# First hand-synchronised kernel for layernorm, 16-head causal attention and a SiLU-gated FFN, with float32r hi/lo splits and a software pipeline over 16 quads

A Trainium2 kernel in raw Bass, reviewed for correctness before it was run.

## The reference

~~~python
import numpy as np
import jax
import jax.numpy as jnp
def _softmax(x, axis=-1):
    return jax.nn.softmax(x, axis=axis)
def _gelu(x):
    return jax.nn.gelu(x, approximate=True)
def _silu(x):
    return jax.nn.silu(x)
def _sigmoid(x):
    return jax.nn.sigmoid(x)
def _layernorm(x, axis=-1, eps=1e-05):
    m = jnp.mean(x, axis=axis, keepdims=True)
    v = jnp.var(x, axis=axis, keepdims=True)
    return (x - m) / jnp.sqrt(v + eps)
def _scatter_add(tgt, idx, src, axis=0):
    return tgt.at[idx].add(src)
def _segment_sum(src, seg, n):
    return jax.ops.segment_sum(src, seg, n)
kernel_name = 'mk_recurrent_d1_jaxref_r8_dbb3de'
def setup_inputs(seed: int=0):
    np.random.seed(seed)
    _w = jnp.asarray
    def _L0_attn_setup():
        import jax, jax.numpy as jnp
        import numpy as np
        D_MODEL, NUM_HEADS, D_HEAD, SEQ, BATCH = (128, 16, 64, 512, 1)
        key = jax.random.key(seed)
        ks = jax.random.split(key, 5)
        scale = 1.0 / np.sqrt(D_MODEL)
        x = jax.random.normal(ks[0], (BATCH, SEQ, D_MODEL), dtype=jnp.float32)
        W_K = jax.random.normal(ks[1], (NUM_HEADS, D_HEAD, D_MODEL), dtype=jnp.float32) * scale
        W_Q = jax.random.normal(ks[2], (NUM_HEADS, D_HEAD, D_MODEL), dtype=jnp.float32) * scale
        W_V = jax.random.normal(ks[3], (NUM_HEADS, D_HEAD, D_MODEL), dtype=jnp.float32) * scale
        W_O = jax.random.normal(ks[4], (D_MODEL, NUM_HEADS * D_HEAD), dtype=jnp.float32) * scale
        return {'x': x, 'W_K': W_K, 'W_Q': W_Q, 'W_V': W_V, 'W_O': W_O}
    _L0_attn_in = _L0_attn_setup()
    def _L0_ffn_setup():
        import jax, jax.numpy as jnp
        import numpy as np
        HIDDEN = 128
        INTER = 512
        key = jax.random.key(seed)
        k1, k2, k3, k4, k5 = jax.random.split(key, 5)
        hidden_states = jax.random.normal(k1, (4, 256, HIDDEN), dtype=jnp.float32)
        W1 = jax.random.normal(k2, (HIDDEN, INTER), dtype=jnp.float32) * (1.0 / np.sqrt(HIDDEN))
        b1 = jax.random.normal(k3, (INTER,), dtype=jnp.float32) * 0.02
        W2 = jax.random.normal(k4, (INTER, HIDDEN), dtype=jnp.float32) * (1.0 / np.sqrt(INTER))
        b2 = jax.random.normal(k5, (HIDDEN,), dtype=jnp.float32) * 0.02
        return {'hidden_states': hidden_states, 'W1': W1, 'b1': b1, 'W2': W2, 'b2': b2}
    _L0_ffn_in = _L0_ffn_setup()
    _d = {'L0_attn_x': _L0_attn_in['x'], 'L0_attn_W_K': _L0_attn_in['W_K'], 'L0_attn_W_Q': _L0_attn_in['W_Q'], 'L0_attn_W_V': _L0_attn_in['W_V'], 'L0_attn_W_O': _L0_attn_in['W_O'], 'L0_ffn_W1': _L0_ffn_in['W1'], 'L0_ffn_b1': _L0_ffn_in['b1'], 'L0_ffn_W2': _L0_ffn_in['W2'], 'L0_ffn_b2': _L0_ffn_in['b2']}
    _x0 = _d['L0_attn_x']
    _d['L0_attn_x'] = jax.random.normal(jax.random.fold_in(jax.random.key(seed), 1), (4, 1024, 128), dtype=_x0.dtype)
    del _x0
    return _d
def reference(L0_attn_x, L0_attn_W_K, L0_attn_W_Q, L0_attn_W_V, L0_attn_W_O, L0_ffn_W1, L0_ffn_b1, L0_ffn_W2, L0_ffn_b2):
    def _L0_attn_ref(x, W_K, W_Q, W_V, W_O):
        import jax, jax.numpy as jnp
        import numpy as np
        D_MODEL, NUM_HEADS, D_HEAD, SEQ, BATCH = (128, 16, 64, 512, 1)
        B, S, D = x.shape
        d_head = W_K.shape[1]
        k = jnp.einsum('ihd,bpd->biph', W_K, x)
        q = jnp.einsum('ihd,bpd->biph', W_Q, x)
        v = jnp.einsum('ihd,bpd->biph', W_V, x)
        scores = jnp.einsum('biph,biqh->biqp', k, q)
        mask = jnp.tril(jnp.ones((S, S), dtype=x.dtype))
        scores_masked = jnp.tril(scores) - 10000000000.0 * (1.0 - mask)
        attn = jax.nn.softmax(scores_masked / np.sqrt(d_head), axis=-1)
        z = jnp.einsum('biph,biqp->biqh', v, attn)
        z_flat = jnp.transpose(z, (0, 2, 1, 3)).reshape(B, S, -1)
        out = jnp.einsum('df,bqf->bqd', W_O, z_flat)
        return out
    def _L0_ffn_ref(hidden_states, W1, b1, W2, b2):
        import jax, jax.numpy as jnp
        import numpy as np
        HIDDEN = 128
        INTER = 512
        h = jax.nn.relu(jnp.einsum('bsh,hi->bsi', hidden_states, W1) + b1)
        return jnp.einsum('bsi,ih->bsh', h, W2) + b2
    x = L0_attn_x
    xn = _layernorm(x, axis=-1)
    s = _L0_attn_ref(xn, L0_attn_W_K, L0_attn_W_Q, L0_attn_W_V, L0_attn_W_O)
    g = _silu(_L0_ffn_ref(xn, L0_ffn_W1, L0_ffn_b1, L0_ffn_W2, L0_ffn_b2))
    x = x + s * g
    return x
_drawn_inputs = setup_inputs
def setup_inputs(seed=0):
    import zlib
    import numpy as np
    out = dict(_drawn_inputs(seed))
    spreads = {}
    factors = {'L0_ffn_b1': 8.0, 'L0_ffn_b2': 8.0}
    for name, (base, spread) in spreads.items():
        noise = np.random.default_rng([zlib.crc32(name.encode()), seed]).standard_normal(out[name].shape)
        drawn = base * np.exp(spread * noise) if base else spread * noise
        out[name] = jnp.asarray(drawn.astype(out[name].dtype))
    for name, factor in factors.items():
        out[name] = (out[name] * factor).astype(out[name].dtype)
    return out
~~~

## The kernel

A first version; none has passed the check yet.

The kernel normalises and transposes x once, stores the full, high and low parts in DRAM, and then walks 16 quads, each two head pairs of one batch. Scores use float32r matmuls on hi/lo splits, with the low half of K stacked under the high half, to stay near fp32 accuracy at float32r speed. Projections for the next head pair, the FFN for 256 tokens, the PV product of the previous unit and the output projection run in the gaps of the score/softmax/transpose loop. All engines are ordered by counting semaphores whose targets are computed from the turn number, with first and last turns peeled.

~~~python
from contextlib import ExitStack
import concourse.bass as bass
from concourse import mybir
from concourse.alu_op_type import AluOpType as ALU
F32 = mybir.dt.float32
F32R = mybir.dt.float32r
BF16 = mybir.dt.bfloat16
ACT = mybir.ActivationFunctionType
AX_X = mybir.AxisListType.X
P = 128
BANK = 512
MASKED = -1.0e10
EPS = 1e-5
class Tally:
    def __init__(self, lead, body, not_first=(), not_last=(), tail=()):
        self.lead, self.tail = list(lead), list(tail)
        self.first = [e for e in body if e not in not_first]
        self.body = list(body)
        self.last = [e for e in body if e not in not_last]
    def upto(self, turn, event):
        if turn.kind == "lead":
            return self.lead.index(event) + 1
        if turn.kind == "first":
            return len(self.lead) + self.first.index(event) + 1
        done = len(self.lead) + len(self.first)
        if turn.kind == "tail":
            return (done + (turn.it - 2) * len(self.body) + len(self.last)
                    + self.tail.index(event) + 1)
        events = self.last if turn.kind == "last" else self.body
        return (turn.it - 1) * len(self.body) + (done + events.index(event) + 1)
class Turn:
    def __init__(self, it, kind):
        self.it, self.kind = it, kind
def attention_gated_by_ffn(nc, x, x_t, wq_t, wk_t, wv_t, wo_t, w1, b1, w2, b2, out_t):
    TOKENS, D = x.shape
    HEADS_DIM = wq_t.shape[1]
    FF = w1.shape[1]
    DH = 64
    SEQ = 1024
    BATCHES = TOKENS // SEQ
    PAIRS = HEADS_DIM // P
    QUADS = BATCHES * PAIRS // 2
    PER_BATCH = QUADS // BATCHES
    TILES = TOKENS // P
    SEQ_TILES = SEQ // P
    FC = FF // P
    FT = TOKENS // QUADS
    SCALE = 1.0 / 8.0
    assert D == P and DH * 2 == P and SCALE == DH ** -0.5 and FC * FT == 2 * BANK
    M_BODY = [(0, "R"), (0, "W1a"), (0, "W1b"), (0, "O"), (1, "R"), (1, "V0"), (1, "V1"), (1, "O"),
              (2, "R"), (2, "W2"), (2, "O"), (3, "R"), (3, "V0"), (3, "V1"), (3, "O")]
    M_USES = Tally(["V0", "V1"], M_BODY, not_first=[(0, "R"), (0, "O")],
                   not_last=[(3, "V0"), (3, "V1")], tail=["R", "O"])
    with ExitStack() as ctx:
        def sb(name, shape, dt=F32):
            return ctx.enter_context(nc.sbuf_tensor(name, shape, dt))
        def psum(name, shape):
            return ctx.enter_context(nc.psum_tensor(name, shape, F32))
        def sem(name):
            return ctx.enter_context(nc.semaphore(name))
        xn_dram = nc.dram_tensor("xn_full", [P, TOKENS], F32, kind="Internal").ap()
        xn_hi_dram = nc.dram_tensor("xn_hi", [P, TOKENS], F32, kind="Internal").ap()
        xn_lo_dram = nc.dram_tensor("xn_lo", [P, TOKENS], F32, kind="Internal").ap()
        xn = [sb(f"xn{i}", [P, SEQ]) for i in (0, 1)]
        xh = [sb(f"xh{i}", [P, SEQ], F32R) for i in (0, 1)]
        xl = [sb(f"xl{i}", [P, SEQ], F32R) for i in (0, 1)]
        w_raw = [sb(f"w_raw{i}", [P, 3 * P]) for i in (0, 1)]
        w_hi = [sb(f"w_hi{i}", [P, 3 * P], F32R) for i in (0, 1)]
        w_lo = [sb(f"w_lo{i}", [P, 3 * P], F32R) for i in (0, 1)]
        wv = [sb(f"wv{i}", [P, P]) for i in (0, 1)]
        wo = [sb(f"wo{i}", [P, P]) for i in (0, 1)]
        q_hi = [sb(f"q_hi{i}", [P, 2, SEQ], F32R) for i in (0, 1)]
        q_lo = [sb(f"q_lo{i}", [P, 2, SEQ], F32R) for i in (0, 1)]
        k_st = [sb(f"k_st{i}", [P, 2, SEQ], F32R) for i in (0, 1)]
        v = [sb(f"v{i}", [P, SEQ_TILES, P]) for i in (0, 1)]
        prob = [sb(f"prob{i}", [P, SEQ]) for i in (0, 1)]
        prob_t = [sb("prob_t0", [P, 2, 4, BANK]), sb("prob_t1", [P, 2, 8, BANK])]
        neg_max = sb("neg_max", [P, 2, 8])
        row_sum = sb("row_sum", [P, 2, 8])
        recip = sb("recip", [P, 8])
        recip_wide = sb("recip_wide", [P, 8, DH])
        recip_t = sb("recip_t", [P, BANK])
        z = sb("z", [P, BANK])
        s_t = sb("s_t", [P, TOKENS])
        g_t = sb("g_t", [P, TOKENS])
        w1_raw = sb("w1_raw", [P, FF])
        w1_hi = sb("w1_hi", [P, FF], F32R)
        w1_lo = sb("w1_lo", [P, FF], F32R)
        w2_sb = sb("w2_sb", [P, FC, P])
        b1_sb = sb("b1_sb", [P, FC])
        b2_sb = sb("b2_sb", [P, 2])
        xf_hi = sb("xf_hi", [P, FT], F32R)
        xf_lo = sb("xf_lo", [P, FT], F32R)
        h_sb = sb("h_sb", [P, FC, FT])
        sig = sb("sig", [P, 2, FT])
        ident = sb("ident", [P, P])
        ident_b = sb("ident_b", [P, P], BF16)
        mask_b = sb("mask_b", [P, P], BF16)
        stats = sb("stats", [P, TILES, 6])
        mean_var = sb("mean_var", [P, TILES, 2])
        rstd = sb("rstd", [P, TILES])
        eps_sb = sb("eps_sb", [P, 1])
        x_nat = prob_t[1][:, :, :, :].rearrange("p h j q -> p (h j q)")[:, 0:TOKENS].rearrange(
            "p (t d) -> p t d", d=D)
        stage = prob_t[0][:, :, :, :].rearrange("p h j q -> p (h j) q")
        x_t_sb = prob_t[0][:, :, :, :].rearrange("p h j q -> p (h j q)")
        score = [psum(f"score{i}", [P, 2 * BANK]) for i in (0, 1)]
        turned = [psum(f"turned{i}", [P, BANK]) for i in (0, 1)]
        z_ps = psum("z_ps", [P, BANK])
        m_ps = psum("m_ps", [P, BANK])
        x_ps = [score[i][:, BANK:2 * BANK] for i in (0, 1)]
        x_in = [sem(f"x_in{b}") for b in range(BATCHES)]
        const_in = sem("const_in")
        const_ready = sem("const_ready")
        zeroed = sem("zeroed")
        s_zeroed = sem("s_zeroed")
        stats_done = sem("stats_done")
        var_ready = sem("var_ready")
        std_ready = sem("std_ready")
        rstd_ready = sem("rstd_ready")
        xn_ready = sem("xn_ready")
        xt_full = sem("xt_full")
        xt_hi_done = sem("xt_hi_done")
        xt_lo_done = sem("xt_lo_done")
        xn_out = [sem(f"xn_out{n}") for n in range(TILES // 4)]
        w1_hi_done = sem("w1_hi_done")
        w1_done = sem("w1_done")
        b2_done = sem("b2_done")
        set_in = [sem(f"set_in{i}") for i in (0, 1)]
        wo_in = [sem(f"wo_in{i}") for i in (0, 1)]
        xf_in = sem("xf_in")
        w_hi_done = sem("w_hi_done")
        w_lo_done = sem("w_lo_done")
        x_full = [sem(f"x_full{i}") for i in (0, 1)]
        x_hi = [sem(f"x_hi{i}") for i in (0, 1)]
        x_free = [sem(f"x_free{i}") for i in (0, 1)]
        scored = sem("scored")
        max_done = sem("max_done")
        exp_done = sem("exp_done")
        turn_full = [sem(f"turn_full{i}") for i in (0, 1)]
        turn_free = [sem(f"turn_free{i}") for i in (0, 1)]
        recip_chain = sem("recip_chain")
        recip_ready = sem("recip_ready")
        pv_done = sem("pv_done")
        recip_t_done = sem("recip_t_done")
        z_done = sem("z_done")
        m_full = sem("m_full")
        m_free = sem("m_free")
        gate_exp = sem("gate_exp")
        gate_chain = sem("gate_chain")
        xt_in = sem("xt_in")
        fin_chain = sem("fin_chain")
        fin_ready = sem("fin_ready")
        out_done = sem("out_done")
        SET_DMAS = 7 * 16
        block = ctx.enter_context(nc.Block())
        def coords(u, n):
            par, blk, il, h = u // 2, u % 2, n // 2, n % 2
            return par, blk, il, h, 4 * blk + il + 1
        def groups(u, n):
            _, blk, _, _, tiles = coords(u, n)
            if blk == 0:
                return [(n % 2, 0, tiles)]
            return [(0, 0, 4), (1, 4, tiles - 4)]
        TURNS_OF = [[sum(1 for n in range(8) for g in groups(u, n) if g[0] == i) for u in range(4)]
                    for i in (0, 1)]
        TURNS = sum(TURNS_OF[0])
        assert TURNS == sum(TURNS_OF[1])
        def turns_before(t, u, n, bank):
            k = sum(TURNS_OF[bank][:u]) + sum(1 for m in range(n) for g in groups(u, m) if g[0] == bank)
            return t.it * TURNS + k
        PREP = [("K", 0), ("K", 1), ("Q", 0, 0), ("Q", 1, 0), ("Q", 0, 1), ("Q", 1, 1)]
        def preps_before(t, u, s):
            return t.it * 6 + (3 + (u // 2) * 3 + s // 2)
        def step_no(t, u, n):
            return t.it * 32 + (u * 8 + n)
        def unit_no(t, u):
            return t.it * 4 + u
        def batch_of(quad):
            return quad // PER_BATCH
        def pair_of(quad, par):
            return (quad % PER_BATCH) * 2 + par
        def next_quad(t):
            return t.it + 1
        def run(engine, body):
            body(Turn(0, "first"))
            with engine.Fori(1, QUADS - 1) as it:
                body(Turn(it, "mid"))
            body(Turn(QUADS - 1, "last"))
        END = Turn(QUADS, "tail")
        @block.sync
        def _(sp):
            xv = x.rearrange("(t p) d -> p t d", p=P)
            def load_set(par, quad):
                tok = bass.ds(batch_of(quad) * SEQ, SEQ)
                col = bass.ds(pair_of(quad, par) * P, P)
                sp.dma_start(xh[par][:, :].bitcast(F32), xn_hi_dram[:, tok]).then_inc(set_in[par], 16)
                sp.dma_start(xl[par][:, :].bitcast(F32), xn_lo_dram[:, tok]).then_inc(set_in[par], 16)
                sp.dma_start(xn[par][:, :], xn_dram[:, tok]).then_inc(set_in[par], 16)
                two = w_raw[par][:, 0:2 * P].rearrange("p (h r c) -> p r h c", h=2, r=2)
                for r in (0, 1):
                    sp.dma_start(two[:, r], wq_t[:, col].rearrange("p (h c) -> p h c", h=2))\
                      .then_inc(set_in[par], 16)
                sp.dma_start(w_raw[par][:, 2 * P:3 * P], wk_t[:, col]).then_inc(set_in[par], 16)
                sp.dma_start(wv[par][:, :], wv_t[:, col]).then_inc(set_in[par], 16)
            def load_wo(par, quad):
                sp.dma_start(wo[par][:, :], wo_t[bass.ds(pair_of(quad, par) * P, P), :])\
                  .then_inc(wo_in[par], 16)
            def load_xf(quad):
                tok = bass.ds(quad * FT, FT)
                sp.dma_start(xf_hi[:, :].bitcast(F32), xn_hi_dram[:, tok]).then_inc(xf_in, 16)
                sp.dma_start(xf_lo[:, :].bitcast(F32), xn_lo_dram[:, tok]).then_inc(xf_in, 16)
            for b in range(BATCHES):
                ts = slice(b * SEQ_TILES, (b + 1) * SEQ_TILES)
                sp.dma_start(x_nat[:, ts, :], xv[:, ts, :]).then_inc(x_in[b], 16)
            sp.dma_start(w1_raw[:, :], w1).then_inc(const_in, 16)
            sp.dma_start(w2_sb[:, :, :], w2.rearrange("(c p) d -> p c d", p=P)).then_inc(const_in, 16)
            with nc.allow_non_contiguous_dma(reason="two small vectors"):
                sp.dma_start(b1_sb[:, :], b1.rearrange("(c p) -> p c", p=P)).then_inc(const_in, 16)
                sp.dma_start(b2_sb[:, 0:1], b2.rearrange("(p a) -> p a", a=1)).then_inc(const_in, 16)
            for b in range(BATCHES):
                for c in range(2):
                    n = 2 * b + c
                    sp.wait_ge(xt_lo_done, n + 1)
                    tok = slice(n * BANK, (n + 1) * BANK)
                    st = 3 * (n % 2)
                    sp.dma_start(xn_dram[:, tok], stage[:, st, :]).then_inc(xn_out[n], 16)
                    sp.dma_start(xn_hi_dram[:, tok], stage[:, st + 1, :]).then_inc(xn_out[n], 16)
                    sp.dma_start(xn_lo_dram[:, tok], stage[:, st + 2, :]).then_inc(xn_out[n], 16)
                if b == 0:
                    for g in (0, 1):
                        sp.wait_ge(xn_out[g], 48)
                    load_set(0, 0)
                    load_set(1, 0)
                    load_xf(0)
                    load_wo(0, 0)
                    load_wo(1, 0)
            for g in range(2, TILES // 4):
                sp.wait_ge(xn_out[g], 48)
            def body(t):
                if t.kind != "last":
                    if t.kind == "first":
                        sp.wait_ge(m_full, 2)
                    else:
                        sp.wait_ge(m_full, M_USES.upto(t, (0, "R")) - 1)
                    load_set(0, next_quad(t))
                if t.kind != "first":
                    sp.wait_ge(m_full, M_USES.upto(t, (0, "O")))
                    load_wo(1, t.it)
                if t.kind != "last":
                    sp.wait_ge(m_full, M_USES.upto(t, (0, "W1b")))
                    load_xf(next_quad(t))
                    sp.wait_ge(m_full, M_USES.upto(t, (1, "V1")))
                    load_set(1, next_quad(t))
                    sp.wait_ge(m_full, M_USES.upto(t, (2, "O")))
                    load_wo(0, next_quad(t))
            run(sp, body)
            sp.wait_ge(pv_done, 4 * QUADS - 1)
            sp.dma_start(x_t_sb, x_t).then_inc(xt_in, 16)
            for c in range(TOKENS // SEQ):
                sp.wait_ge(fin_ready, c + 1)
                tok = slice(c * SEQ, (c + 1) * SEQ)
                sp.dma_start(out_t[:, tok], g_t[:, tok]).then_inc(out_done, 16)
            sp.wait_ge(out_done, 16 * (TOKENS // SEQ))
        @block.gpsimd
        def _(pool):
            nc.gpsimd.memset(ident[:, :], 0.0).then_inc(zeroed, 1)
            nc.gpsimd.memset(ident_b[:, :], 0.0).then_inc(zeroed, 1)
            nc.gpsimd.memset(mask_b[:, :], 0.0).then_inc(zeroed, 1)
            nc.gpsimd.memset(eps_sb[:, :], EPS).then_inc(zeroed, 1)
            pool.wait_ge(zeroed, 4)
            for m in (ident, ident_b):
                nc.gpsimd.affine_select(out=m[:, :], in_=m[:, :], compare_op=ALU.not_equal, fill=1.0,
                                        base=0, pattern=[[-1, P]], channel_multiplier=1)\
                  .then_inc(const_ready, 1)
            nc.gpsimd.affine_select(out=mask_b[:, :], in_=mask_b[:, :], compare_op=ALU.is_ge,
                                    fill=MASKED * SCALE, base=0, pattern=[[-1, P]],
                                    channel_multiplier=1).then_inc(const_ready, 1)
            nc.gpsimd.memset(s_t[:, :], 0.0).then_inc(s_zeroed, 1)
        @block.tensor
        def _(pe):
            mm = nc.tensor.matmul
            def three_passes(out, w, cols, hi, lo):
                w_h, w_l = w
                mm(out, w_h[:, cols], hi, start=True, stop=False)
                mm(out, w_h[:, cols], lo, start=False, stop=False)
                return mm(out, w_l[:, cols], hi, start=False, stop=True)
            def scores(u, n):
                par, blk, il, h, tiles = coords(u, n)
                q0 = (4 * blk + il) * P
                diag = score[n % 2][:, (tiles - 1) * P:tiles * P]
                lo, hi = 0, tiles * P
                for c0 in range(0, hi, BANK):
                    width = max(min(hi - c0, BANK), 2 * P)
                    dst = score[n % 2][:, c0:c0 + width]
                    keys = k_st[par][:, h, c0:c0 + width]
                    on_diag = c0 + BANK >= hi
                    mm(dst, q_hi[par][:, h, q0:q0 + P], keys, start=True, stop=False)
                    last = mm(dst, q_lo[par][:, h, q0:q0 + P], keys, start=False, stop=not on_diag)
                last = mm(diag, ident_b[:, :], mask_b[:, :], start=False, stop=True)
                last.then_inc(scored, 1)
            def turn_step(t, u, n):
                pe.wait_ge(exp_done, step_no(t, u, n) + 1)
                for bank, j0, count in groups(u, n):
                    before = turns_before(t, u, n, bank)
                    if not (t.kind == "first" and before == 0):
                        pe.wait_ge(turn_free[bank], before)
                    for j in range(count):
                        last = nc.tensor.transpose(turned[bank][:, j * P:(j + 1) * P],
                                                   prob[n % 2][:, (j0 + j) * P:(j0 + j + 1) * P],
                                                   ident[:, :])
                    last.then_inc(turn_full[bank], 1)
            def project(t, u, s):
                par = 1 if u == 0 else 0
                bank, what = s % 2, PREP[s]
                tok = slice(what[-1] * BANK, (what[-1] + 1) * BANK)
                before = s // 2 if u < 0 else preps_before(t, u, s)
                if not (u < 0 and before == 0):
                    pe.wait_ge(x_free[bank], before)
                if s == 0:
                    if u < 0:
                        pe.wait_ge(set_in[0], SET_DMAS)
                        pe.wait_ge(w_lo_done, 1)
                    else:
                        pe.wait_ge(set_in[par], (t.it + (1 if u == 0 else 2)) * SET_DMAS)
                        pe.wait_ge(w_lo_done, t.it * 2 + (2 if u == 0 else 3))
                cols = slice(2 * P, 3 * P) if what[0] == "K" else slice(what[1] * P, (what[1] + 1) * P)
                three_passes(x_ps[bank], (w_hi[par], w_lo[par]), cols, xh[par][:, tok], xl[par][:, tok])\
                    .then_inc(x_full[bank], 1)
            def use_m(t, key):
                pe.wait_ge(m_free, M_USES.upto(t, key) - 1)
            def project_v(par, half):
                for i in range(4):
                    j = 4 * half + i
                    last = mm(m_ps[:, i * P:(i + 1) * P], xn[par][:, j * P:(j + 1) * P], wv[par][:, :],
                              start=True, stop=True)
                last.then_inc(m_full, 1)
            def ffn_up(c0):
                for c in (c0, c0 + 1):
                    last = three_passes(m_ps[:, (c - c0) * FT:(c - c0 + 1) * FT], (w1_hi, w1_lo),
                                        slice(c * P, (c + 1) * P), xf_hi[:, :], xf_lo[:, :])
                last.then_inc(m_full, 1)
            def ffn_down():
                for c in range(FC):
                    last = mm(m_ps[:, 0:FT], w2_sb[:, c, :], h_sb[:, c, :], start=(c == 0), stop=(c == FC - 1))
                last.then_inc(m_full, 1)
            def turn_recip(units_done):
                pe.wait_ge(recip_ready, units_done)
                for il in range(4):
                    last = nc.tensor.transpose(m_ps[:, il * P:(il + 1) * P],
                                               recip_wide[:, 2 * il:2 * il + 2, :].rearrange("p h c -> p (h c)"),
                                               ident[:, :])
                last.then_inc(m_full, 1)
            def times_v(u, js):
                par, blk = u // 2, u % 2
                count = 4 * (blk + 1)
                for j in js:
                    q0 = max(0, j - 4 * blk) * P
                    for h in (0, 1):
                        last = mm(z_ps[h * DH:(h + 1) * DH, q0:BANK], v[par][:, j, h * DH:(h + 1) * DH],
                                  prob_t[blk][:, h, j, q0:BANK], start=(j == 0), stop=(j == count - 1))
                if js[-1] == count - 1:
                    last.then_inc(pv_done, 1)
            def before_times_v(t, units_done, copies):
                for i in (0, 1):
                    pe.wait_ge(turn_free[i], copies[i])
                if not (t.kind == "first" and units_done == 1):
                    pe.wait_ge(z_done, units_done - 1)
            def project_o(units_done, par, wo_count):
                pe.wait_ge(wo_in[par], wo_count * 16)
                pe.wait_ge(z_done, units_done)
                mm(m_ps[:, :], wo[par][:, :], z[:, :], start=True, stop=True).then_inc(m_full, 1)
            pe.wait_ge(const_ready, 3)
            for n in range(TILES // 4):
                pe.wait_ge(xn_ready, 4 * (n + 1))
                if n >= 2:
                    pe.wait_ge(xt_lo_done, n - 1)
                for i in range(4):
                    last = nc.tensor.transpose(turned[n % 2][:, i * P:(i + 1) * P], x_nat[:, 4 * n + i, :],
                                               ident[:, :])
                last.then_inc(xt_full, 1)
            for s in range(6):
                project(None, -1, s)
            for half in (0, 1):
                if half:
                    pe.wait_ge(m_free, 1)
                project_v(0, half)
            for i in (0, 1):
                pe.wait_ge(x_free[i], 3)
            pe.wait_ge(xt_lo_done, TILES // 4)
            scores(0, 0)
            def body(t):
                for u in range(4):
                    par, blk = u // 2, u % 2
                    prev = (u - 1) % 4
                    has_prev = not (t.kind == "first" and u == 0)
                    prep = not (t.kind == "last" and u >= 2)
                    for n in range(8):
                        if not (t.kind == "last" and u == 3 and n == 7):
                            nu, nn = (u, n + 1) if n < 7 else ((u + 1) % 4, 0)
                            if nu % 2 == 1 and nn < 2:
                                done = preps_before(t, nu - 1, 4) + 1 if not (t.kind == "last" and nu == 3) \
                                    else preps_before(t, 0, 4) + 1
                                pe.wait_ge(x_free[nn], done)
                            scores(nu, nn)
                        if blk == 0 and n < 6 and prep:
                            project(t, u, n)
                        if n == 1 and has_prev:
                            use_m(t, (u, "R"))
                            turn_recip(unit_no(t, u))
                        if 1 <= n <= 4 and has_prev:
                            if n == 1:
                                before_times_v(t, unit_no(t, u), [turns_before(t, u, 0, i) for i in (0, 1)])
                            times_v(prev, [n - 1] if prev % 2 == 0 else [2 * n - 2, 2 * n - 1])
                        if blk == 1 and n in (2, 4) and prep:
                            half = n // 2 - 1
                            use_m(t, (u, f"V{half}"))
                            project_v(1 - par, half)
                        if u == 0 and n in (2, 4):
                            if n == 2:
                                pe.wait_ge(xf_in, (t.it + 1) * 32)
                                if t.kind == "first":
                                    pe.wait_ge(w1_done, 1)
                            use_m(t, (0, "W1a" if n == 2 else "W1b"))
                            ffn_up(n - 2)
                        if u == 2 and n == 2:
                            use_m(t, (2, "W2"))
                            ffn_down()
                        if n == 6 and has_prev:
                            use_m(t, (u, "O"))
                            project_o(unit_no(t, u), prev // 2, t.it if u == 0 else t.it + 1)
                        turn_step(t, u, n)
            run(pe, body)
            use_m(END, "R")
            turn_recip(unit_no(END, 0))
            before_times_v(END, unit_no(END, 0), [turns_before(END, 0, 0, i) for i in (0, 1)])
            times_v(3, list(range(8)))
            use_m(END, "O")
            project_o(unit_no(END, 0), 1, QUADS)
        @block.scalar
        def _(act):
            copy = lambda dst, src, scale=1.0: nc.scalar.activation(dst, src, ACT.Copy, scale=scale)
            def exponential(t, u, n):
                _, _, _, _, tiles = coords(u, n)
                g = step_no(t, u, n) if t is not None else 0
                act.wait_ge(max_done, g + 1)
                if t is not None and not (t.kind == "first" and u == 0 and n < 2):
                    last_u, last_n = (u, n - 2) if n >= 2 else (u - 1, n + 6)
                    bank = groups(last_u % 4, last_n)[-1][0]
                    act.wait_ge(turn_full[bank], turns_before(t, last_u, last_n, bank) + 1 if last_u >= 0
                                else turns_before(t, 0, 0, bank) + 1
                                - sum(1 for m in range(last_n, 8) for x_ in groups(3, m) if x_[0] == bank))
                i = u % 2
                nc.scalar.activation(prob[n % 2][:, 0:tiles * P], score[n % 2][:, 0:tiles * P], ACT.Exp,
                                     bias=neg_max[:, i, n:n + 1],
                                     accum_out=row_sum[:, i, n:n + 1]).then_inc(exp_done, 1)
            def copy_turned(t, u, n):
                for bank, j0, count in groups(u, n):
                    if bank == 0:
                        par, blk, il, h, _ = coords(u, n)
                        act.wait_ge(turn_full[0], turns_before(t, u, n, 0) + 1)
                        copy(prob_t[blk][:, h, j0:j0 + count, il * P:(il + 1) * P],
                             turned[0][:, 0:count * P].rearrange("p (j q) -> p j q", q=P))\
                            .then_inc(turn_free[0], 1)
            def project_hi(par, s, before):
                bank, what = s % 2, PREP[s]
                tok = slice(what[-1] * BANK, (what[-1] + 1) * BANK)
                act.wait_ge(x_full[bank], before + 1)
                if what[0] == "Q":
                    copy(q_hi[par][:, what[1], tok], x_ps[bank], SCALE).then_inc(x_hi[bank], 1)
                else:
                    copy(k_st[par][0:DH, 0, tok], x_ps[bank][0:DH, :])
                    copy(k_st[par][DH:P, 1, tok], x_ps[bank][DH:P, :]).then_inc(x_hi[bank], 1)
            def split_w(par, count):
                act.wait_ge(set_in[par], count * SET_DMAS)
                copy(w_hi[par][:, :], w_raw[par][:, :]).then_inc(w_hi_done, 1)
            def copy_recip_t(t, key, units_done):
                act.wait_ge(m_full, M_USES.upto(t, key))
                if not (t.kind == "first" and units_done == 1):
                    act.wait_ge(z_done, units_done - 1)
                copy(recip_t[:, :], m_ps[:, :]).then_inc(m_free, 1)
            act.wait_ge(var_ready, 1)
            act.wait_ge(zeroed, 4)
            nc.scalar.activation(rstd[:, :], mean_var[:, :, 1], ACT.Sqrt, bias=eps_sb[:, 0:1])\
              .then_inc(std_ready, 1)
            for n in range(TILES // 4):
                act.wait_ge(xt_full, n + 1)
                if n >= 2:
                    act.wait_ge(xn_out[n - 2], 48)
                st = 3 * (n % 2)
                copy(stage[:, st, :], turned[n % 2][:, :])
                copy(stage[:, st + 1, :].bitcast(F32R), turned[n % 2][:, :]).then_inc(xt_hi_done, 1)
            act.wait_ge(const_in, 64)
            copy(w1_hi[:, :], w1_raw[:, :]).then_inc(w1_hi_done, 1)
            split_w(0, 1)
            split_w(1, 1)
            for s in range(6):
                project_hi(0, s, s // 2)
            act.wait_ge(m_full, 1)
            copy(v[0][:, 0:4, :].rearrange("p j f -> p (j f)"), m_ps[:, :]).then_inc(m_free, 1)
            exponential(None, 0, 0)
            def body(t):
                for u in range(4):
                    par, blk = u // 2, u % 2
                    has_prev = not (t.kind == "first" and u == 0)
                    prep = not (t.kind == "last" and u >= 2)
                    for n in range(8):
                        if blk == 0 and n < 6 and prep:
                            project_hi(1 - par, n, preps_before(t, u, n))
                        if n == 1 and has_prev:
                            copy_recip_t(t, (u, "R"), unit_no(t, u))
                        if u == 0 and n == 2:
                            act.wait_ge(m_full, M_USES.upto(t, (0, "W1a")))
                            for c in (0, 1):
                                last = nc.scalar.activation(h_sb[:, c, :], m_ps[:, c * FT:(c + 1) * FT], ACT.Relu,
                                                            bias=b1_sb[:, c:c + 1])
                            last.then_inc(m_free, 1)
                        if blk == 1 and n == 2 and prep:
                            act.wait_ge(m_full, M_USES.upto(t, (u, "V0")))
                            copy(v[1 - par][:, 0:4, :].rearrange("p j f -> p (j f)"), m_ps[:, :]).then_inc(m_free, 1)
                        if u == 2 and n == 2:
                            act.wait_ge(m_full, M_USES.upto(t, (2, "W2")))
                            if t.kind == "first":
                                act.wait_ge(b2_done, 1)
                            nc.scalar.activation(sig[:, 0, :], m_ps[:, 0:FT], ACT.Exp, bias=b2_sb[:, 1:2],
                                                 scale=-1.0).then_inc(gate_exp, 1)
                        if blk == 1 and n == 5 and t.kind != "last":
                            split_w(0 if u == 1 else 1, t.it + 2)
                        if not (t.kind == "last" and u == 3 and n == 7):
                            if n < 7:
                                exponential(t, u, n + 1)
                            elif u < 3:
                                exponential(t, u + 1, 0)
                            else:
                                exponential(Turn(t.it + 1, "mid"), 0, 0)
                        if n == 0 and t.kind != "first" or n == 0 and u >= 2:
                            act.wait_ge(pv_done, unit_no(t, u) - 1)
                        copy_turned(t, u, n)
            run(act, body)
            copy_recip_t(END, "R", unit_no(END, 0))
        @block.vector
        def _(dve):
            def row_max(t, u, n):
                _, _, _, _, tiles = coords(u, n)
                dve.wait_ge(scored, (step_no(t, u, n) if t is not None else 0) + 1)
                nc.vector.tensor_reduce(out=neg_max[:, u % 2, n:n + 1], in_=score[n % 2][:, 0:tiles * P],
                                        axis=AX_X, op=ALU.max, negate=True).then_inc(max_done, 1)
            def copy_turned(t, u, n):
                for bank, j0, count in groups(u, n):
                    if bank == 1:
                        par, blk, il, h, _ = coords(u, n)
                        dve.wait_ge(turn_full[1], turns_before(t, u, n, 1) + 1)
                        nc.vector.tensor_copy(prob_t[blk][:, h, j0:j0 + count, il * P:(il + 1) * P],
                                              turned[1][:, 0:count * P].rearrange("p (j q) -> p j q", q=P))\
                          .then_inc(turn_free[1], 1)
            def project_lo(par, s, before):
                bank, what = s % 2, PREP[s]
                tok = slice(what[-1] * BANK, (what[-1] + 1) * BANK)
                dve.wait_ge(x_hi[bank], before + 1)
                if what[0] == "Q":
                    nc.vector.scalar_tensor_tensor(
                        out=q_lo[par][:, what[1], tok], in0=x_ps[bank], scalar=SCALE,
                        in1=q_hi[par][:, what[1], tok].bitcast(F32), op0=ALU.mult, op1=ALU.subtract)\
                      .then_inc(x_free[bank], 1)
                else:
                    nc.vector.tensor_tensor(k_st[par][DH:P, 0, tok], x_ps[bank][0:DH, :],
                                            k_st[par][0:DH, 0, tok].bitcast(F32), ALU.subtract)
                    nc.vector.tensor_tensor(k_st[par][0:DH, 1, tok], x_ps[bank][DH:P, :],
                                            k_st[par][DH:P, 1, tok].bitcast(F32), ALU.subtract)\
                      .then_inc(x_free[bank], 1)
            def split_w(par, count):
                dve.wait_ge(w_hi_done, count)
                nc.vector.tensor_tensor(w_lo[par][:, :], w_raw[par][:, :], w_hi[par][:, :].bitcast(F32),
                                        ALU.subtract).then_inc(w_lo_done, 1)
            def reciprocals(t, u):
                done = unit_no(t, u)
                dve.wait_ge(exp_done, step_no(t, u, 0))
                nc.vector.reciprocal(recip[:, :], row_sum[:, (u - 1) % 2, :]).then_inc(recip_chain, 1)
                dve.wait_ge(recip_chain, done)
                nc.vector.tensor_copy(recip_wide[:, :, :], recip[:, :].unsqueeze(2).to_broadcast([P, 8, DH]))\
                  .then_inc(recip_ready, 1)
            def normalise(t, key, done):
                dve.wait_ge(pv_done, done)
                dve.wait_ge(m_free, M_USES.upto(t, key))
                nc.vector.tensor_tensor(z[:, :], z_ps[:, :], recip_t[:, :], ALU.mult).then_inc(z_done, 1)
            def add_output(t, key, tok):
                dve.wait_ge(m_full, M_USES.upto(t, key))
                nc.vector.tensor_tensor(s_t[:, tok], m_ps[:, :], s_t[:, tok], ALU.add).then_inc(m_free, 1)
            for b in range(BATCHES):
                dve.wait_ge(x_in[b], 16)
                for i in range(b * SEQ_TILES, (b + 1) * SEQ_TILES):
                    nc.vector.bn_stats(stats[:, i, :], x_nat[:, i, :]).then_inc(stats_done, 1)
            for i in range(TILES):
                dve.wait_ge(stats_done, TILES if i else TILES)
                last = nc.vector.bn_aggr(mean_var[:, i, :], stats[:, i, :])
            last.then_inc(var_ready, 1)
            dve.wait_ge(std_ready, 1)
            nc.vector.reciprocal(rstd[:, :], rstd[:, :]).then_inc(rstd_ready, 1)
            dve.wait_ge(rstd_ready, 1)
            def normalise_tiles(n):
                for i in range(4 * n, 4 * n + 4):
                    nc.vector.tensor_scalar(x_nat[:, i, :], x_nat[:, i, :], mean_var[:, i, 0:1], rstd[:, i:i + 1],
                                            ALU.subtract, ALU.mult).then_inc(xn_ready, 1)
            normalise_tiles(0)
            normalise_tiles(1)
            for n in range(TILES // 4):
                if n + 2 < TILES // 4:
                    normalise_tiles(n + 2)
                dve.wait_ge(xt_hi_done, n + 1)
                st = 3 * (n % 2)
                nc.vector.tensor_tensor(stage[:, st + 2, :].bitcast(F32R), turned[n % 2][:, :],
                                        stage[:, st + 1, :], ALU.subtract).then_inc(xt_lo_done, 1)
            dve.wait_ge(w1_hi_done, 1)
            nc.vector.tensor_tensor(w1_lo[:, :], w1_raw[:, :], w1_hi[:, :].bitcast(F32), ALU.subtract)\
              .then_inc(w1_done, 1)
            nc.vector.tensor_scalar(b2_sb[:, 1:2], b2_sb[:, 0:1], -1.0, None, ALU.mult).then_inc(b2_done, 1)
            split_w(0, 1)
            split_w(1, 2)
            for s in range(6):
                project_lo(0, s, s // 2)
            dve.wait_ge(m_full, 2)
            nc.vector.tensor_copy(v[0][:, 4:8, :].rearrange("p j f -> p (j f)"), m_ps[:, :]).then_inc(m_free, 1)
            row_max(None, 0, 0)
            for g in range(TILES // 4):
                dve.wait_ge(xn_out[g], 48)
            dve.wait_ge(s_zeroed, 1)
            def body(t):
                for u in range(4):
                    par, blk = u // 2, u % 2
                    has_prev = not (t.kind == "first" and u == 0)
                    prep = not (t.kind == "last" and u >= 2)
                    for n in range(8):
                        if not (t.kind == "last" and u == 3 and n == 7):
                            if n < 7:
                                row_max(t, u, n + 1)
                            elif u < 3:
                                row_max(t, u + 1, 0)
                            else:
                                row_max(Turn(t.it + 1, "mid"), 0, 0)
                        if n == 0 and has_prev:
                            reciprocals(t, u)
                        if n == 5 and has_prev:
                            normalise(t, (u, "R"), unit_no(t, u))
                        if blk == 0 and n < 6 and prep:
                            project_lo(1 - par, n, preps_before(t, u, n))
                        if u == 0 and n == 4:
                            dve.wait_ge(m_full, M_USES.upto(t, (0, "W1b")))
                            for c in (2, 3):
                                last = nc.vector.tensor_scalar(h_sb[:, c, :], m_ps[:, (c - 2) * FT:(c - 1) * FT],
                                                               b1_sb[:, c:c + 1], 0.0, ALU.add, ALU.max)
                            last.then_inc(m_free, 1)
                        if blk == 1 and n == 4 and prep:
                            dve.wait_ge(m_full, M_USES.upto(t, (u, "V1")))
                            nc.vector.tensor_copy(v[1 - par][:, 4:8, :].rearrange("p j f -> p (j f)"), m_ps[:, :])\
                              .then_inc(m_free, 1)
                        if u == 2 and n == 2:
                            dve.wait_ge(gate_exp, t.it + 1)
                            nc.vector.tensor_scalar(sig[:, 1, :], sig[:, 0, :], 1.0, None, ALU.add)\
                              .then_inc(gate_chain, 1)
                            dve.wait_ge(gate_chain, t.it * 2 + 1)
                            nc.vector.reciprocal(sig[:, 0, :], sig[:, 1, :]).then_inc(gate_chain, 1)
                            dve.wait_ge(gate_chain, t.it * 2 + 2)
                            nc.vector.scalar_tensor_tensor(
                                out=g_t[:, bass.ds(t.it * FT, FT)], in0=m_ps[:, 0:FT], scalar=b2_sb[:, 0:1],
                                in1=sig[:, 0, :], op0=ALU.add, op1=ALU.mult).then_inc(m_free, 1)
                        if blk == 1 and n == 5 and t.kind != "last":
                            split_w(0 if u == 1 else 1, t.it * 2 + (3 if u == 1 else 4))
                        if n == 6 and has_prev:
                            quad = t.it if u else t.it - 1
                            add_output(t, (u, "O"),
                                       bass.ds(batch_of(quad) * SEQ + ((u - 1) % 2) * BANK, BANK))
                        copy_turned(t, u, n)
            run(dve, body)
            reciprocals(END, 0)
            normalise(END, "R", unit_no(END, 0))
            add_output(END, "O", bass.ds(TOKENS - BANK, BANK))
            dve.wait_ge(xt_in, 16)
            dve.wait_ge(m_free, M_USES.upto(END, "O"))
            for c in range(BATCHES):
                tok = slice(c * SEQ, (c + 1) * SEQ)
                nc.vector.tensor_tensor(s_t[:, tok], s_t[:, tok], g_t[:, tok], ALU.mult).then_inc(fin_chain, 1)
            for c in range(BATCHES):
                tok = slice(c * SEQ, (c + 1) * SEQ)
                dve.wait_ge(fin_chain, c + 1)
                nc.vector.tensor_tensor(g_t[:, tok], s_t[:, tok], x_t_sb[:, tok], ALU.add).then_inc(fin_ready, 1)
def kernel(L0_attn_x, L0_attn_W_K, L0_attn_W_Q, L0_attn_W_V, L0_attn_W_O, L0_ffn_W1, L0_ffn_b1,
           L0_ffn_W2, L0_ffn_b2):
    import numpy as np
    import concourse.bacc as bacc
    from concourse.bass_utils import run_bass_kernel_spmd
    lay = np.ascontiguousarray
    batches, seq, d = L0_attn_x.shape
    x = lay(np.asarray(L0_attn_x).reshape(batches * seq, d))
    feature_major = lambda w: lay(np.asarray(w).reshape(-1, d).T)
    arrays = {
        "x": x, "x_t": lay(x.T),
        "wq_t": feature_major(L0_attn_W_Q), "wk_t": feature_major(L0_attn_W_K),
        "wv_t": feature_major(L0_attn_W_V), "wo_t": lay(np.asarray(L0_attn_W_O).T),
        "w1": lay(L0_ffn_W1), "b1": lay(L0_ffn_b1), "w2": lay(L0_ffn_W2), "b2": lay(L0_ffn_b2),
    }
    nc = bacc.Bacc("TRN2", target_bir_lowering=False, num_devices=1)
    args = [nc.dram_tensor(name, a.shape, F32, kind="ExternalInput").ap() for name, a in arrays.items()]
    out_t = nc.dram_tensor("out_t", (d, batches * seq), F32, kind="ExternalOutput").ap()
    attention_gated_by_ffn(nc, *args, out_t)
    done = run_bass_kernel_spmd(nc, [arrays], core_ids=[0])
    return lay(done.results[0]["out_t"].T).reshape(batches, seq, d)
~~~

## The check

The check is the build for the chip, then a run in the instruction-level simulator with its race detector on. The run must end, and the outputs must be finite and agree with the reference within bounds. The ways it can end:

A. it passes
B. a data race: two accesses to the same memory (SBUF, PSUM or DRAM) that nothing orders, a PSUM bank conflict among them
C. a semaphore race: a wait that different increments can meet, or an increment or clear that is not ordered with a wait and can change what the wait sees
D. deadlock or hang: instructions wait on each other for ever, whether the build finds the cycle, the simulator stops, or the run times out
E. NaN or inf turns up in an output or on the way
F. wrong values: finite, but they differ from the reference by more than the check allows
G. a read of memory that was never written or still holds another tile's data, or an access out of bounds
H. the build refuses the kernel: no space, an operand or instruction that the hardware rules do not allow, or a check of the builder such as low-precision accumulation
I. the chip stops the program with an error

## The review, before the run

**Space.** The SBUF tensors add up to about 203.3 KiB per partition. The SBUF page of the Trainium skill gives about 208 KiB usable. PSUM is 4+2+1+1 = 8 banks. Both fit.

**`m_ps` (one bank, many users).** PE waits for `upto - 1` on `m_free`, and each use has exactly one `m_free` increment. W2 is read by ACT, then by DVE after `gate_exp`, and only DVE frees it. The lead has 2 uses, the first turn 13, each middle turn 15 and the last turn 13, which matches `Tally`. The tail offset is 15 + 14·15 + 13. PE's order R, W1a, W1b, O / R, V0, V1, O / R, W2, O / R, V0, V1, O equals `M_BODY`. The mixed ACT/DVE increments are serialised, so no count is ambiguous.

**`score` and `x_ps`.** Projections use the second bank of each score buffer, only while `blk == 0` scores fit the first bank. `project(u, 0)` follows `turn_step(u-1, 7)`, which waited for the exps of steps 6 and 7. Going back to two-bank scores, PE waits `x_free[nn]` for 6, then 9, then 12, matching `preps_before(...) + 1`. The same waits cover the q and k writes.

**`turned` / `prob` / `prob_t`.** Each bank makes 4+8+4+8 = 24 turns per quad. The `u == 0, n < 2` correction in `exponential` gives T−1 and T, as needed. ACT's reuse of `prob_t` waits `pv_done >= unit_no - 1`. DVE gets the same order from `normalise` in the previous unit.

**`stage` aliasing `prob_t[0]`.** ACT never waits on `xn_out[6]` or `xn_out[7]`. However, its first `copy_turned` follows `exponential(t, 0, 1)`, which needs `max_done >= 2`. DVE issues that second maximum only after waiting on every `xn_out`. The final `x_t_sb` load waits `pv_done >= 63`, the last read of `prob_t[0]`.

**DMA reuse.** `load_set(0)` waits for all uses of the earlier turn (2 in the first turn). `load_set(1)` waits for `(1, "V1")`. The ACT and DVE reads of `w_raw` reach SP through `w_lo_done` and PE. `set_in` rises by 112 per set and `xf_in` by 32. `wo_in` totals 16 loads for each parity. No two `load_set`, `load_xf` or `load_wo` calls share a semaphore in flight without an ordered wait between.

**Same-engine reads after writes.** The `recip`, `sig`, `rstd`, `stats` and final `s_t` chains have explicit waits. Successive `add_output` calls on the same columns are ordered through `m_free`, PE and `m_full`.

**Initialisation.** `max(min(hi - c0, BANK), 2 * P)` reads extra keys, but all of `k_st` is written. PV starts at `q0 = 0`, so the whole of `z_ps` is opened. The triangular reads of `prob_t` match what was written. The two heads accumulate in different quadrants of `z_ps`; the PSUM page makes those groups independent.

**Deadlock.** At each `(u, n)`, PE issues the next scores before waiting on ACT. DVE publishes `recip_ready` at n=0 for PE at n=1. PV ends at n=4, z is ready at n=5 and O comes at n=6. The tail follows the same order. No cycle was found.

**Numerics.** The causal mask is −1.25e9 after the 1/8 scale. Only lo·lo is dropped in the projections. PV, FFN-down and O are fp32. Biased variance, the SiLU form and the output layout match the reference.

**Least trusted.** `xh`, `xl`, `xf_hi` and `xf_lo` are float32r matmul operands filled by DMA through `.bitcast(F32)`. The DMA page says a float32r destination always casts and that casts need GpSimd, so the bitcast avoids that rule. The data was rounded when `stage` was written. A builder demanding that the operand's own writer be float32r would still refuse it. Nothing in the code settles this. Register-valued waits, and `//` and `%` inside `bass.ds`, carry a smaller build risk.

A 0.49, B 0.09, C 0.03, D 0.06, E 0.02, F 0.07, G 0.03, H 0.20, I 0.01

Forecast: A

## The result

The version passed the check.

## Why

The build accepted the kernel, and the simulator run ended with no race reported and outputs within bounds. No other run is shown, so every slip below is reasoned from the code and not run.

**`m_ps`.** One bank serves five kinds of use (the reciprocal transpose, FFN-up, FFN-down, V and O), and each use is released once. PE waits in `use_m` for `M_USES.upto(t, key) - 1`. The totals are 2 in the lead, 13 in the first turn, 15 in each of 14 middle turns, 13 in the last turn and 2 in the tail.
- If `not_first` had been left empty, PE would wait at the first `"W1a"` for 3 releases with only 2 made, and would hang.
- W2 has two readers, ACT and then DVE, but only DVE's final instruction carries `.then_inc(m_free, 1)`. A second `m_free` increment for this use, made by ACT, would put the count one ahead. `(3, "V0")` could then overwrite the bank while ACT still copies the reciprocals out of it.

**`stage` inside `prob_t[0]`.** In the setup, ACT's own waits reach only `xn_out[n - 2]`, so groups 6 and 7 are not covered there. The order comes from DVE. It runs `dve.wait_ge(xn_out[g], 48)` for every group before `run(dve, body)`, so the second `max_done` comes after all stores. ACT needs `max_done` at 2 in `exponential(t, 0, 1)` before its first `copy_turned`. Without that DVE loop, ACT could write slot 0 while the store of group 6 reads it.

**`x_t_sb` inside `prob_t[0]`.** `sp.wait_ge(pv_done, 4 * QUADS - 1)` is 63, which covers unit 62, the last with `blk == 0`. Unit 63 reads `prob_t[1]`. A wait for 62 would let the load overwrite probabilities still in use.

**Set reuse.** In the first turn `sp.wait_ge(m_full, 2)` covers both lead projections of V. A wait for 1 would let `load_set(0, ...)` overwrite `xn[0]` and `wv[0]` under the second half.

**Accumulation.**
- `times_v` interleaves two heads in one bank, but `z_ps[h * DH:(h + 1) * DH, q0:BANK]` puts them in different 32-partition quadrants, so one head's start does not clear the other's bits.
- `ffn_up` finishes all three passes of one chunk before it opens the next. With the passes in the outer loop, the second chunk's start would clear the first chunk's bits, and the first chunk's next pass would overwrite its partial sum.
- The mask matmul joins the group left open by `stop=not on_diag`.

**Numbers.** Q weights are loaded twice per head, so each head's q fills both partition halves. `k_st` holds high K in one half and low K in the other. The score matmuls with `q_hi` and `q_lo` therefore include all four hi/lo products. The low-by-low product is dropped in `three_passes`, which the K and Q projections and `ffn_up` use.

**float32r operands filled by DMA.** The build accepted `xh[par][:, :].bitcast(F32)` as a DMA destination that a float32r matmul later reads. The pass does not say which rule allows it, or whether the rounding done when `stage` was written was needed for that.

**Not settled.** The error margin is not shown. Several waits may be redundant: `pv_done` in ACT's loop guards a write that also follows `turn_full`, which PE raises after the same PV matmuls. The pass does not show which waits are needed.

## On a chip

The pass leaves open whether the chip gives the same float32r products and Exp values within bounds, and whether the long chain of counted waits holds at real engine and DMA timing. The code shows how far the result leans on both, through the hi/lo splits and the `m_ps` counts; no run on a chip is shown.

## The review in hindsight

The forecast was right. The deciding step was counting with real totals: 2, 13, 15 and 13 uses of `m_ps` with the tail offset, 24 turns per bank and quad, and 63 for `pv_done`. The strongest single step was closing the `stage` alias, where ACT has no wait of its own on `xn_out[6]` or `xn_out[7]` and the order runs through DVE's second row maximum.

The review put 0.20 on a refused build mainly because of the DMA-filled float32r operands. The result removes that doubt, but no line of the code would have removed it earlier, so leaving it open was fair.

Two thin places remain. The deadlock paragraph follows PE, ACT and DVE but not SP, whose body, after the wait before `load_set(0, ...)`, waits in order for `(0, "O")`, `(0, "W1b")`, `(1, "V1")` and `(2, "O")`. Each of these comes before the use that needs the load behind it, so they do hold. The constants were also skipped: DVE has no wait on `const_in`, and `b1_sb` and `b2_sb` reach it through `act.wait_ge(const_in, 64)` and then `w1_hi_done`.

## What to carry to other kernels

When one PSUM bank serves many users on a counting semaphore, count one release per use through the lead, first, middle, last and tail turns, and check that a use with two readers is released only by the later one and that the later one waits for the earlier. When a setup buffer shares bytes with a main-loop buffer, find the wait for its last DMA, and if the writing engine has none, trace the chain through another engine. Within one bank and quadrant, finish one accumulation group before a matmul with `start=True` opens the next.
